# A change to a kernel

A Trainium2 kernel in Tile. Each change is traced through the code before it is run; then its result is given, and at the end why.

## The inputs

The reference program's inputs, by name, type and shape:

~~~text
x: float32 [16, 128, 512]
ctx_1024: float32 [16, 2048, 512]
L0_xattn_wq: float32 [512, 512]
L0_xattn_bq: float32 [512]
L0_xattn_wk: float32 [512, 512]
L0_xattn_bk: float32 [512]
L0_xattn_wv: float32 [512, 512]
L0_xattn_bv: float32 [512]
L0_xattn_wo: float32 [512, 512]
L0_xattn_bo: float32 [512]
L0_attn_in_proj_w: float32 [2048, 512]
L0_attn_conv_w: float32 [1024, 4]
L0_attn_conv_b: float32 [1024]
L0_attn_x_proj_w: float32 [64, 1024]
L0_attn_dt_proj_w: float32 [1024, 32]
L0_attn_dt_proj_b: float32 [1024]
L0_attn_A_log: float32 [1024, 16]
L0_attn_D: float32 [1024]
L0_attn_out_proj_w: float32 [512, 1024]
L0_attn_mlp_w1: float32 [2048, 512]
L0_attn_mlp_b1: float32 [2048]
L0_attn_mlp_w2: float32 [512, 2048]
L0_attn_mlp_b2: float32 [512]
L0_attn_norm1_w: float32 [512]
L0_ffn_cond: float32 [4, 2048, 256]
L0_ffn_mask: float32 [4, 2048]
L0_ffn_W_shared: float32 [512, 512]
L0_ffn_W_expert: float32 [512, 512]
L0_ffn_W_gate: float32 [512, 7]
L0_ffn_bias: float32 [512]
~~~

## The kernel

This version passes the check below. Parts that the changes do not touch are left out, as marked.

~~~python
from contextlib import ExitStack
import concourse.bass as bass
import concourse.tile as tile
from concourse import mybir
from concourse._compat import with_exitstack
from concourse.masks import make_identity
FP = mybir.dt.float32
AF = mybir.ActivationFunctionType
ALU = mybir.AluOpType
AX = mybir.AxisListType
PSUM = bass.MemoryType.PSUM
DRAM = bass.MemoryType.DRAM
P = 128
B, NQ, D, S = 16, 128, 512, 2048
H, HD = 16, 32
KC = D // P
SB = S // 512
DI, DS, DTR = 1024, 16, 32
EC = DI // P
DFF = 2048
FC = DFF // P
GB = 2
GT = GB * NQ
WS = 6
MB = 2
MT = MB * NQ
NE = 7
NH = 4
@with_exitstack
def perceiver_layer(ctx: ExitStack, tc: tile.TileContext, a: dict, out: bass.AP):
    nc = tc.nc
    const = ctx.enter_context(tc.tile_pool(name="const", bufs=1))
    dram = ctx.enter_context(tc.tile_pool(name="dram", bufs=1, space=DRAM))
    ident = const.tile([P, P], FP, tag="ident", name="ident")
    make_identity(nc, ident)
    def const_in(name, shape):
        t = const.tile(shape, FP, tag=name, name=name)
        nc.gpsimd.dma_start(t, a[name])
        return t
    def row_in(pool, name):
        t = pool.tile([P, D], FP, tag=name, name=name)
        nc.gpsimd.dma_start(t, a[name].partition_broadcast(P))
        return t
    x1d = dram.tile([B, NQ, D], FP, tag="x1d", name="x1d")
    zd = [dram.tile([NQ, D], FP, tag=f"zd{b}", name=f"zd{b}") for b in range(B)]
    xnd = [dram.tile([NQ, D], FP, tag=f"xnd{b}", name=f"xnd{b}") for b in range(B)]
    bcd = [dram.tile([2 * DS, GT], FP, tag=f"bcd{g}", name=f"bcd{g}") for g in range(B // GB)]
    mv = const.tile([P, B, 2], FP, tag="mv", name="mv")
    rstd = const.tile([P, B], FP, tag="rstd", name="rstd")
    mvz = const.tile([P, B, 2], FP, tag="mvz", name="mvz")
    def moments(pool, dst, src):
        st = pool.tile([P, 6], FP, tag="st", name="st", bufs=4)
        nc.vector.bn_stats(st, src)
        nc.vector.bn_aggr(dst, st)
    def mean_square(pool, dst, m):
        for j in range(m.shape[1]):
            mean, var = m[:, j, 0:1], m[:, j, 1:2]
            nc.vector.tensor_scalar(dst[:, j : j + 1], mean, mean, var, ALU.mult, ALU.add)
    def root_first(pool, src, eps):
        n = src.shape[1]
        v, y, t = (pool.tile([P, MB], FP, tag=k, name=k)[:, 0:n] for k in ("rv", "ry", "rt"))
        nc.vector.tensor_scalar_add(v, src, eps)
        return v, y, t
    def root_second(v, y, t):
        nc.scalar.activation(y, v, AF.Ln)
        nc.scalar.activation(y, y, AF.Exp, scale=-0.5)
    def root_third(dst, v, y, t):
        for j in range(v.shape[1]):
            dj, vj, yj, tj = (x[:, j : j + 1] for x in (dst, v, y, t))
            nc.vector.tensor_scalar(tj, yj, yj, vj, ALU.mult, ALU.mult)
            nc.vector.tensor_scalar(tj, tj, -0.5, 1.5, ALU.mult, ALU.add)
            nc.vector.tensor_scalar(dj, yj, tj, None, ALU.mult)
    def inv_sqrt(pool, dst, src, eps):
        r = root_first(pool, src, eps)
        root_second(*r)
        root_third(dst, *r)
    NG = B // GB
    NU = B * SB * 4
    LAG = 22
    Z_GATES = (20, 22, 25, 34, 36, 38, 40, 50)
    NF = B // MB
    with ExitStack() as es:
        acon = es.enter_context(tc.tile_pool(name="acon", bufs=1))
        keep = es.enter_context(tc.tile_pool(name="keep", bufs=2))
        ssm = es.enter_context(tc.tile_pool(name="ssm", bufs=2))
        psum = es.enter_context(tc.tile_pool(name="psum", bufs=1, space=PSUM))
        att = es.enter_context(ExitStack())
        pool = att.enter_context(tc.tile_pool(name="att", bufs=2))
        es.enter_context(tc.manual_schedule())
        def acon_in(name, shape, src=None):
            t = acon.tile(shape, FP, tag=name, name=name)
            nc.gpsimd.dma_start(t, a[name] if src is None else src)
            return t
        banks = [psum.tile([P, 512], FP, tag=f"s{j}", name=f"bank{j}") for j in range(4)]
        avp = psum.tile([P, 4, P], FP, tag="av", name="avp")
        hst = psum.tile([P, NH // 2, GT], FP, tag="h0", name="hst")
        pa = psum.tile([P, 2, 256], FP, tag="pa", name="pa")
        pc = psum.tile([P, 2, 256], FP, tag="pc", name="pc")
# ... lines 99 to 103 left out
        nc.vector.tensor_scalar_mul(bq, bq, scale)
        ctx_t, kts, vts, qts, prs, pts, avs, stats, xts = ({} for _ in range(9))
        wfac, cfac, held = {}, {}, {}
        def heads(ps):
            return ps.rearrange("p (k q) -> p k q", q=P)
        def halves(ps):
            return ps.rearrange("p (k q) -> p k q", q=256)
        def load_ctx(g, names=("c00", "c10", "c11", "c01")):
            for n in names:
                j, c = int(n[1]), int(n[2])
                t = pool.tile(
                    [P, 2, 256], FP, tag=n, name=f"{n}_{g}", bufs=1 if n == "c01" else 2
                )
                nc.sync.dma_start(
# ... lines 118 to 123 left out
        def load_w(i, b):
            for c in range(KC):
                t = ssm.tile([P, KC, P], FP, tag="ws", name=f"wqo{i}_{b}_{c}", bufs=WS)
                if i == 0:
                    nc.sync.dma_start(t, a["wqkvo"][i][:, :, c * P : (c + 1) * P])
                else:
                    nc.sync.dma_start(t.rearrange("p a b -> p (a b)"), a["wqkvo"][i][:, c, :])
                wts_in[i, b, c] = t
        def load_x(b):
            t = keep.tile([P, D], FP, tag="x", name=f"x{b}", bufs=4)
            nc.sync.dma_start(t, a["x"][b])
            xts[b] = t
        def reload_x(b):
            t = keep.tile([P, D], FP, tag="x", name=f"xn{b}", bufs=4)
            nc.sync.dma_start(t, xnd[b])
            xts[b] = t
        def split(u):
            return u // 16, u // 4 % 4, u % 4
        FACTORS = {
# ... lines 143 to 150 left out
        def load_factors(of, i):
            for o, j, name in ((0, 0, "a11"), (0, 1, "a12"), (1, 1, "a22"), (1, 0, "s3")):
                t = pool.tile([P, 2, 256], FP, tag=of + name, name=of + name, bufs=1)
                nc.sync.dma_start(
                    t, a["wqkvo"][i][:, 2 * j : 2 * j + 2, o * 256 : (o + 1) * 256]
                )
                wfac[of, name] = t
        def weight_sums(of):
            a11, a12, a22, s3 = (wfac[of, n] for n in ("a11", "a12", "a22", "s3"))
            for n in ("s1", "s2", "s4"):
                wfac[of, n] = pool.tile([P, 2, 256], FP, tag=of + n, name=of + n, bufs=1)
            s1, s2, s4 = (wfac[of, n] for n in ("s1", "s2", "s4"))
            nc.vector.tensor_tensor(s1, s3, a22, ALU.add)
            nc.vector.tensor_tensor(s2, s1, a11, ALU.subtract)
            nc.vector.tensor_tensor(s3, a11, s3, ALU.subtract)
            nc.vector.tensor_tensor(s4, a12, s2, ALU.subtract)
        def ctx_sums(g, names):
            b11, b12, b21, b22 = (ctx_t[g, j, c] for j in range(2) for c in range(2))
            for n in names:
                t = pool.tile([P, 2, 256], FP, tag=n, name=f"{n}_{g}", bufs=1)
                cfac[g, n] = t
                x, y = {
                    "t1": lambda: (b12, b11),
                    "t2": lambda: (b22, cfac[g, "t1"]),
                    "t3": lambda: (b22, b12),
                    "t4": lambda: (b21, cfac[g, "t2"]),
                }[n]()
                nc.gpsimd.tensor_tensor(t, x, y, ALU.subtract)
        def product(of, g, i, ps):
            w, x = FACTORS[i]
            w, x = wfac[of, w], ctx_t[g, *x] if isinstance(x, tuple) else cfac[g, x]
            l, m = (w, x) if of == "k" else (x, w)
            for r in range(2):
                for kc in range(2):
                    nc.tensor.matmul(
                        ps[:, r, :],
                        l[:, kc, r * P : (r + 1) * P],
                        m[:, kc, :],
                        start=(i in (1, 2, 5) and r == 0 and kc == 0),
                        stop=(r == 1 and kc == 1),
                        skip_group_check=True,
                    )
        def k_sum(g, o, c, pc, x):
            for r in range(2):
                hg = 2 * o + r
                if (g, hg) not in kts:
                    kts[g, hg] = pool.tile(
                        [P, 512], FP, tag=f"kt{hg}", name=f"kt{g}_{hg}", bufs=1 + (hg == 3)
                    )
                t = kts[g, hg][:, c * 256 : (c + 1) * 256]
                if pc is None:
                    nc.scalar.activation(t, x[:, r, :], AF.Identity, bias=bk[:, hg : hg + 1])
                else:
                    nc.vector.scalar_tensor_tensor(
                        t, pc[:, r, :], bk[:, hg : hg + 1], x[:, r, :], ALU.add, ALU.add
                    )
        def v_sum(g, o, c, pc, x):
            t = pool.tile([P, 2, 256], FP, tag=f"v{o}{c}", name=f"v{g}_{o}{c}", bufs=1)
            vts[g, o, c] = t
            if pc is None:
                nc.scalar.copy(t, x)
            else:
                nc.vector.tensor_tensor(t, pc, x, ALU.add)
        sums = {"k": k_sum, "v": v_sum}
        def x_products(of, g, ph, pa, pc):
            for i, ps in (((1, pa), (2, pc)), ((7, pa), (5, pc)))[ph]:
                product(of, g, i, ps)
        def hold(key, g, pa, tag):
            t = pool.tile([P, 2, 256], FP, tag=tag, name=f"{tag}{key}{g}", bufs=1)
            nc.scalar.copy(t, pa)
            held[key] = t
        def x_sums(of, g, ph, pa, pc):
            sums[of](g, ph, ph, pc, held[of])
        def y_products(of, g, ph, pa, pc):
            for i, ps in (((6, pa),), ((3, pc), (4, pa)))[ph]:
                product(of, g, i, ps)
        def y_sums(of, g, ph, pa, pc, tag="u2"):
            if ph == 0:
                hold(of + "u2", g, pa, tag)
            else:
                sums[of](g, 0, 1, pc, held[of + "u2"])
                sums[of](g, 1, 0, None, pa)
        def scores(u):
            b, sb, hg = split(u)
            for j in range(4):
                rows = slice(j * HD, (j + 1) * HD)
                nc.tensor.matmul(
                    banks[j], qts[b][rows, hg, :], kts[u // 4, hg][rows, :], start=True, stop=True
                )
            del kts[u // 4, hg]
        def maxima(u):
            b, sb, hg = split(u)
            for j in range(4):
                nc.vector.tensor_reduce(
                    stats[b][0][j][:, sb, hg : hg + 1], banks[j], AX.X, ALU.max, negate=True
                )
        def exps(u):
            b, sb, hg = split(u)
            nm, sm = stats[b]
            pr = pool.tile([P, 4, 512], FP, tag="pr", name=f"pr{u}", bufs=1)
            for j in range(4):
                h = hg * 4 + j
                nc.scalar.activation(
                    pr[:, j, :],
                    banks[j],
                    AF.Exp,
                    bias=nm[j][:, sb, hg : hg + 1],
                    accum_out=sm[:, sb, h : h + 1],
                )
            prs[u] = pr
        def turn(u, i, bank):
            ps = heads(banks[bank])
            for j in range(4):
                nc.tensor.transpose(ps[:, j, :], prs[u][:, j, i * P : (i + 1) * P], ident)
            pT = pool.tile([P, 4, P], FP, tag="pT", name="pT", bufs=4)
            if i == 2 and u % 16 > 2:
                nc.vector.tensor_copy(pT, ps)
            else:
                nc.scalar.copy(pT, ps)
            pts[u, i] = pT
        def weighted(u):
            b, sb, hg = split(u)
            for i in range(4):
                for j in range(4):
# ... lines 275 to 286 left out
            if hg == 3:
                t = keep.tile([P, 4, P], FP, tag="avs", name=f"avs{b}_{sb}", bufs=4)
                nc.scalar.copy(t, avp)
                avs[b, sb] = t
        def moments_of(b):
            moments(keep, mv[:, b, :], xts[b])
            xts[b, "r"] = root_first(keep, mv[:, b, 1:2], 1e-5)
        def root_of(b):
            root_second(*xts[b, "r"])
        def normal(b):
            x = xts[b]
            root_third(rstd[:, b : b + 1], *xts.pop((b, "r")))
            xn = keep.tile([P, D], FP, tag="aT", name="xn", bufs=1)
            nc.vector.tensor_scalar(
                xn, x, mv[:, b, 0:1], rstd[:, b : b + 1], ALU.subtract, ALU.mult
            )
            nc.gpsimd.tensor_tensor(x, x, bo, ALU.add)
            xts[b, "n"] = xn
            nm = [keep.tile([P, SB, 4], FP, tag=f"nm{j}", name=f"nm{b}_{j}") for j in range(4)]
            sm = keep.tile([P, SB, H], FP, tag="sm", name=f"sm{b}")
            stats[b] = nm, sm
        def turned(b, ps):
            xn = xts.pop((b, "n"))
            for kc in range(KC):
                nc.tensor.transpose(heads(ps)[:, kc, :], xn[:, kc * P : (kc + 1) * P], ident)
            xnT = keep.tile([P, KC, P], FP, tag="fx", name="xnT")
            nc.vector.tensor_copy(xnT, heads(ps))
            xts[b, "t"] = xnT
        def queries(b, ps):
            xnT = xts.pop((b, "t"))
            for oc in range(KC):
                wq = wts_in.pop((0, b, oc))
                for kc in range(KC):
                    nc.tensor.matmul(
                        heads(ps)[:, oc, :],
                        wq[:, kc, :],
                        xnT[:, kc, :],
                        start=(kc == 0),
                        stop=(kc == KC - 1),
                    )
            qT = pool.tile([P, KC, P], FP, tag="qT", name=f"qT{b}")
            for oc in range(KC):
                nc.scalar.activation(
                    qT[:, oc, :],
                    heads(ps)[:, oc, :],
                    AF.Identity,
                    bias=bq[:, oc : oc + 1],
                    scale=scale,
                )
            qts[b] = qT
        def joined(b):
            parts, sm = stats[b]
            nm = keep.tile([P, SB, H], FP, tag="nm", name=f"nm{b}")
            for j in range(4):
                nc.vector.tensor_copy(
                    nm.rearrange("p s (k j) -> p s k j", j=4)[:, :, :, j], parts[j]
                )
            lo = keep.tile([P, 1, H], FP, tag="lo", name="lo")
            flat = lo.rearrange("p a h -> p (a h)")
            nc.vector.tensor_reduce(flat, nm.rearrange("p s h -> p h s"), AX.X, ALU.min)
            nc.vector.tensor_tensor(nm, lo.to_broadcast([P, SB, H]), nm, ALU.subtract)
            stats[b] = nm, sm, lo, flat
        def shares(b):
            nc.scalar.activation(stats[b][0], stats[b][0], AF.Exp)
        def joined_second(b):
            nm, sm, lo, flat = stats[b]
            nc.vector.tensor_tensor(sm, sm, nm, ALU.mult)
            nc.vector.tensor_reduce(flat, sm.rearrange("p s h -> p h s"), AX.X, ALU.add)
            nc.vector.reciprocal(lo, lo)
        def joined_third(b):
            nm, sm, lo, flat = stats[b]
            stats[b] = nm
            nc.vector.tensor_tensor(nm, nm, lo.to_broadcast([P, SB, H]), ALU.mult)
        fxs = {}
        def spread_out(b, sb):
            fx = keep.tile([P, H, HD], FP, tag="fx", name="fx")
            nc.gpsimd.tensor_copy(fx, stats[b][:, sb, :].unsqueeze(2).to_broadcast([P, H, HD]))
            fxs[b, sb] = fx.rearrange("p h d -> p (h d)")
        def scaled(b, sb, ps):
            fx = fxs.pop((b, sb))
            for hg in range(4):
                nc.tensor.transpose(heads(ps)[:, hg, :], fx[:, hg * P : (hg + 1) * P], ident)
            t = avs.pop((b, sb))
            if sb == 0:
                aT = keep.tile([P, KC, P], FP, tag="aT", name="aT", bufs=1)
                avs[b] = aT
                nc.vector.tensor_tensor(aT, t, heads(ps), ALU.mult)
            else:
                nc.vector.tensor_tensor(t, t, heads(ps), ALU.mult)
                nc.gpsimd.tensor_tensor(avs[b], avs[b], t, ALU.add)
        def out_proj(aT, b, ps):
            for kc in range(KC):
                wo = wts_in.pop((3, b, kc)).rearrange("p a b -> p (a b)")
                nc.tensor.matmul(ps, aT[:, kc, :], wo, start=(kc == 0), stop=(kc == KC - 1))
        def attended(b, ps):
            aT, x = avs.pop(b), xts[b]
            out_proj(aT, b, ps)
            nc.vector.tensor_tensor(x, x, ps, ALU.add)
            nc.sync.dma_start(x1d[b], x)
            moments_of(b)
        xproj = acon_in("xproj", [P, EC, DTR + 2 * DS])
        convw = acon_in("convw", [P, EC, 4])
# ... lines 389 to 394 left out
        def bt(t):
            return t.rearrange("p (b t) -> p b t", b=GB)
        def load_win(g, i):
            t = ssm.tile([P, KC, P], FP, tag="ws", name=f"win{g}_{i}", bufs=WS)
            nc.sync.dma_start(t, a["win"][i // 4][:, :, (i % 4) * P : (i % 4 + 1) * P])
            wts_in[g, i] = t
        def load_wout(g, i, ec):
            t = ssm.tile([P, KC, P], FP, tag="ws", name=f"wout{g}_{i}_{ec}", bufs=WS)
            nc.sync.dma_start(t.rearrange("p a b -> p (a b)"), a["wout"][:, ec, :])
            wts_in[g, i, ec] = t.rearrange("p a b -> p (a b)")
        def normed(b):
            x = xts[b]
            root_third(rstd[:, b : b + 1], *xts.pop((b, "r")))
            nc.vector.tensor_scalar(
                x, x, mv[:, b, 0:1], rstd[:, b : b + 1], ALU.subtract, ALU.mult
            )
        def z_turned(b, ps):
            g, i = divmod(b, GB)
            if i == 0:
                zTs[g] = ssm.tile([P, KC, GT], FP, tag="zT", name=f"zT{g}", bufs=1)
            for kc in range(KC):
                nc.tensor.transpose(heads(ps)[:, kc, :], xts[b][:, kc * P : (kc + 1) * P], ident)
            nc.sync.dma_start(xnd[b], xts.pop(b))
            nc.scalar.copy(zTs[g][:, :, i * NQ : (i + 1) * NQ], heads(ps))
        def in_proj(g, i, ps):
            w = wts_in.pop((g, i))
            for kc in range(KC):
                nc.tensor.matmul(
                    ps, w[:, kc, :], zTs[g][:, kc, :], start=(kc == 0), stop=(kc == KC - 1)
                )
        def x_part(g, ec, ps):
            ps = ps[:, 0:GT]
            in_proj(g, ec, ps)
            t = ssm.tile([P, GT], FP, tag="xa", name=f"xa{g}_{ec}", bufs=10)
# ... lines 429 to 431 left out
            for k in (2, 1, 0):
                s = 3 - k
                nc.vector.scalar_tensor_tensor(
# ... lines 435 to 438 left out
                    ALU.mult,
                    ALU.add,
                )
            xas[g, ec] = t
        def z_part(g, ec, ps):
            ps = ps[:, 0:GT]
            in_proj(g, EC + ec, ps)
            t = ssm.tile([P, GT], FP, tag="zs", name=f"zs{g}_{ec}", bufs=16)
            nc.scalar.copy(t, ps)
            zss[g, ec] = t
        def silu_first(g, ec, ts):
            v = ts[g, ec]
            t = ssm.tile([P, GT], FP, tag="sg", name="sg", bufs=4)
            nc.scalar.activation(t, v, AF.Abs)
            nc.scalar.activation(t, t, AF.Exp, scale=-1.0)
            nc.scalar.activation(t, t, AF.Ln, bias=1.0)
            sgs.append((v, t))
        def silu_second():
            for v, t in sgs:
                nc.vector.scalar_tensor_tensor(t, v, 0.0, t, ALU.min, ALU.subtract)
        def silu_third():
            for v, t in sgs:
                nc.scalar.activation(t, t, AF.Exp)
                nc.gpsimd.tensor_tensor(v, v, t, ALU.mult)
            sgs.clear()
        def x_proj(g, ps):
            ps = ps[0 : DTR + 2 * DS, 0:GT]
            for ec in range(EC):
                nc.tensor.matmul(
                    ps, xproj[:, ec, :], xas[g, ec], start=(ec == 0), stop=(ec == EC - 1)
                )
            nc.vector.tensor_copy(xd[0 : DTR + 2 * DS, :], ps)
            nc.sync.dma_start(bcd[g], xd[DTR : DTR + 2 * DS, :])
        def load_bc(t, base):
            if 0 <= t < 32 * NG:
                g, q = t // 32, t % 4
                x = ssm.tile([P, NH, GT], FP, tag=f"bc{base}", name=f"bc{t}_{base}")
                rows = bcd[g][base + q * NH : base + (q + 1) * NH, :]
                nc.sync.dma_start(
                    x.rearrange("p n t -> p (n t)"),
                    rows.rearrange("n t -> (n t)").partition_broadcast(P),
                )
                bcs[t, base] = x
        xd = ssm.tile([P, GT], FP, tag="xd", name="xd", bufs=1)
        dtw = ssm.tile([P, P], FP, tag="dtw", name="dtw", bufs=1)
        nc.vector.memset(xd, 0.0)
        nc.vector.memset(dtw, 0.0)
        def load_dtproj(ec):
            nc.sync.dma_start(dtw[0:DTR, :], a["dtproj"][:, ec * P : (ec + 1) * P])
        def dt_first(g, ec, ps):
            ps = ps[:, 0:GT]
            nc.tensor.matmul(ps, dtw, xd, start=True, stop=True)
            e = ssm.tile([P, GT], FP, tag="e", name="e", bufs=1)
            nc.scalar.activation(e, ps, AF.Abs, bias=dtb[:, ec : ec + 1])
            nc.scalar.activation(e, e, AF.Exp, scale=-1.0)
            dt = ssm.tile([P, GT], FP, tag="dt", name="dt")
            nc.vector.tensor_scalar(dt, ps, dtb[:, ec : ec + 1], 0.0, ALU.add, ALU.max)
            u = ssm.tile([P, GT], FP, tag="u", name="u", bufs=1)
            nc.gpsimd.tensor_scalar(u, e, 1.0, 1.0, ALU.mult, ALU.add)
            dts[g, ec] = dt, e, u
        def dt_second(g, ec):
            dt, e, u = dts[g, ec]
            nc.vector.scalar_tensor_tensor(e, u, 1.0, e, ALU.subtract, ALU.subtract)
            l = ssm.tile([P, GT], FP, tag="l", name="l", bufs=1)
            nc.scalar.activation(l, u, AF.Ln)
            dts[g, ec] = dt, e, l
        def dt_third(g, ec):
            dt, e, u = dts[g, ec]
            nc.gpsimd.tensor_tensor(dt, dt, e, ALU.subtract)
            nc.gpsimd.tensor_tensor(dt, dt, u, ALU.add)
            dx = ssm.tile([P, GT], FP, tag="dx", name="dx")
            nc.gpsimd.tensor_tensor(dx, dt, xas[g, ec], ALU.mult)
            dts[g, ec] = dt, dx
        def inputs(g, r):
# ... lines 513 to 515 left out
            for i in range(2):
                w = ssm.tile([P, NH // 2, GT], FP, tag="w", name=f"w{i}", bufs=4)
# ... lines 518 to 524 left out
        def states(g, r, i):
            return pc if i and 32 * (g + 1) + LAG + r >= NU - 2 else hst
        def anew(h):
            nc.vector.memset(h.rearrange("p n (b t) -> p (n b) t", b=GB)[:, :, 0:1], 0.0)
        def decays(g, r, i):
            ec, q = divmod(r, 4)
            dt, h = dts[g, ec][0], states(g, r, i)
            for k in range(NH // 2):
# ... lines 533 to 538 left out
                )
            if q == 0 and i == 1:
                x = xas[g, ec]
                nc.scalar.activation(x, x, AF.Copy, scale=dskip[:, ec : ec + 1])
        def scan(g, r, i):
            ec, q = divmod(r, 4)
            w, h = wts[g, r][i], states(g, r, i)
            flat = h.rearrange("p n t -> p (n t)")
            nc.vector.tensor_tensor_scan(
                flat, flat, w.rearrange("p n t -> p (n t)"), 0.0, ALU.mult, ALU.add
            )
            nc.vector.tensor_tensor(
                w, h, bcs[g * 32 + r, DS][:, i * NH // 2 : (i + 1) * NH // 2, :], ALU.mult
            )
            anew(h)
            if q == 0 and i == 0:
                ysum[g, ec] = w
            elif (q, i) == (0, 1):
                s = ssm.tile([P, 2, GT], FP, tag="ysum", name="ysum", bufs=1)
                nc.gpsimd.tensor_tensor(s, ysum[g, ec], w, ALU.add)
                ysum[g, ec] = s
            else:
                s = ysum[g, ec]
                nc.gpsimd.tensor_tensor(s, s, w, ALU.add)
            if (q, i) == (3, 1):
                y = ysum[g, ec][:, 0, :]
                nc.gpsimd.tensor_tensor(y, y, ysum[g, ec][:, 1, :], ALU.add)
                nc.gpsimd.tensor_tensor(y, y, xas[g, ec], ALU.add)
                nc.gpsimd.tensor_tensor(zss[g, ec], y, zss[g, ec], ALU.mult)
                del ysum[g, ec], xas[g, ec], dts[g, ec]
        def projected(g, i, ps):
            b = g * GB + i
            x = xts.pop(b)
            for ec in range(EC):
# ... lines 573 to 579 left out
                if ec + WS < EC:
                    load_wout(g, i, ec + WS)
            nc.vector.tensor_tensor(x, x, ps, ALU.add)
            moments(keep, mvz[:, b, :], x)
            if b // MB == NF - 1:
                xrs[b] = x
            else:
                nc.sync.dma_start(zd[b], x)
            done.add(b)
        fpool, fcs, xrs, hss, mTs, fTs, accs, stage, done = [], {}, {}, {}, {}, {}, {}, {}, set()
        wfs, free_banks = {}, []
        def open_ffn():
            p = es.enter_context(tc.tile_pool(name="ffn", bufs=1))
            fpool.append(p)
            def put_in(name, src, shape):
                t = p.tile(shape, FP, tag=name, name=name)
                nc.sync.dma_start(t, src)
                fcs[name] = t
            turned_pair(0)
            load_wf(0, 1, 0)
            put_in("b1", a["b1"], [P, FC])
            load_wf(0, 1, 1)
        def load_rows():
            for name in ("b2", "fbias"):
                fcs[name] = fpool[0].tile([P, D], FP, tag=name, name=name)
                nc.sync.dma_start(fcs[name], a[name].partition_broadcast(P))
            for name, n in (("wg", NE), ("wsh", D)):
                fcs[name] = fpool[0].tile([P, KC, n], FP, tag=name, name=name)
                nc.sync.dma_start(fcs[name], a[name])
        def load_wex():
            fcs["wex"] = fpool[0].tile([P, KC, D], FP, tag="wex", name="wex")
            nc.sync.dma_start(fcs["wex"], a["wex"])
        def flat(ps):
            return ps.rearrange("p k q -> p (k q)")
        def bank():
            return free_banks.pop(0)
        def give_back(*ps):
            free_banks.extend(ps)
        def seqs(m):
            return [(i, m * MB + i) for i in range(MB)]
        def load_wf(m, k, q):
            for i in range(2):
                t = fpool[0].tile([P, 1024], FP, tag="wf", name=f"wf{m}_{k}_{q}_{i}", bufs=6)
                if k == 1:
                    t = t.rearrange("p (a b) -> p a b", b=256)
                    nc.sync.dma_start(t, a["w1"][q][:, :, i * 256 : (i + 1) * 256])
                else:
                    t = t.rearrange("p (a b) -> p a b", b=512)
                    nc.sync.dma_start(t, a["w2"][:, q * 4 + i * 2 : q * 4 + i * 2 + 2, :])
                wfs[m, k, q, i] = t
        def load_normw():
            fcs["normw"] = acon.tile([P, D], FP, tag="bo", name="normw")
            nc.sync.dma_start(fcs["normw"], a["normw"].partition_broadcast(P))
        def load_z(m):
            for i, b in seqs(m):
                assert b in done
                if m:
                    xrs[b] = fpool[0].tile([P, D], FP, tag="xr", name=f"xr{b}", bufs=6)
                else:
                    xrs[b] = keep.tile([P, D], FP, tag="x", name=f"xr{b}", bufs=4)
                nc.sync.dma_start(xrs[b], zd[b])
        def load_x1(m):
            for i, b in seqs(m):
                stage[b, "x1"] = fpool[0].tile([P, D], FP, tag="x1", name=f"x1_{b}", bufs=2)
                nc.sync.dma_start(stage[b, "x1"], x1d[b])
        def small(name, shape):
            return keep.tile(shape, FP, tag=name, name=name, bufs=2)
        def z_norm(m):
            ms, r = small("ms", [P, MB]), small("rz", [P, MB])
            mean_square(keep, ms, mvz[:, m * MB : (m + 1) * MB, :])
            inv_sqrt(keep, r, ms, 1e-6)
            for i, b in seqs(m):
                nc.vector.scalar_tensor_tensor(
                    xrs[b], xrs[b], r[:, i : i + 1], fcs["normw"], ALU.mult, ALU.mult
                )
        def turned_in(src, b, key, ps=None):
            ps = bank() if ps is None else ps
            for kc in range(KC):
                nc.tensor.transpose(heads(ps)[:, kc, :], src[:, kc * P : (kc + 1) * P], ident)
            stage[b, key] = ps
        def x_turned(m, ii):
            for i in ii:
                b = m * MB + i
                turned_in(stage.pop((b, "xf")), b, "fT")
            for i in ii:
                b = m * MB + i
                fTs[b] = fpool[0].tile([P, KC, NQ], FP, tag=f"fT{i}", name=f"fT{b}")
                ps = stage.pop((b, "fT"))
                nc.vector.tensor_copy(fTs[b], heads(ps))
                give_back(ps)
        def turned_pair(m):
            t = fpool[0].tile([P, KC, MT], FP, tag="mT", name=f"mT{m}")
            mTs[m] = t
            for i, b in seqs(m):
                copy = nc.vector.tensor_copy if i else nc.scalar.copy
                ps = stage.pop((b, "mT"))
                copy(t[:, :, i * NQ : (i + 1) * NQ], heads(ps))
                give_back(ps)
        def hidden(m, q):
            ps = [bank(), bank()]
            for j in range(4):
                w = wfs[m, 1, q, j // 2]
# ... lines 682 to 690 left out
        def gelus(m, q):
            ps = stage.pop((m, q))
            t = fpool[0].tile([P, 4, MT], FP, tag="hs", name=f"hs{m}_{q}", bufs=4)
# ... lines 694 to 704 left out
        def second(m, q):
            if q == 0:
                accs[m] = [bank(), bank()]
            order = [(j, i) for j in range(4) for i in range(MB)]
            if q == 3:
                order.sort(key=lambda ji: ji[1])
            for j, i in order:
                nc.tensor.matmul(
                    accs[m][i],
                    hss[m, q][:, j, i * NQ : (i + 1) * NQ],
                    wfs[m, 2, q, j // 2][:, j % 2, :],
                    start=(q == 0 and j == 0),
                    stop=(q == 3 and j == 3),
                )
        def with_b2(m):
            for i, b in seqs(m):
                nc.gpsimd.tensor_tensor(xrs[b], xrs[b], fcs["b2"], ALU.add)
        def mlp_sum(m, ii):
            n = len(ii)
            mv2, r, ms = small("mv2", [P, n, 2]), small("r2", [P, n]), small("ms", [P, n])
            for j, i in enumerate(ii):
                x = xrs[m * MB + i]
                nc.vector.tensor_tensor(x, x, accs[m][i], ALU.add)
                give_back(accs[m][i])
                moments(keep, mv2[:, j, :], x)
            mean_square(keep, ms, mv2)
            inv_sqrt(keep, r, ms, 1e-6)
            stage[m, *ii, "r2"] = r
        def mlp_norm(m, ii):
            n, r = len(ii), stage.pop((m, *ii, "r2"))
            mv3, r3 = small("mv3", [P, n, 2]), small("r3", [P, n])
            for j, i in enumerate(ii):
# ... lines 737 to 740 left out
                )
                nc.vector.tensor_tensor(x, x, stage.pop((b, "x1")), ALU.add)
                moments(keep, mv3[:, j, :], x)
            inv_sqrt(keep, r3, mv3[:, :, 1], 1e-5)
            stage[m, *ii, "r3"] = mv3, r3
        def flat_tile(name):
            return fpool[0].tile([P, D], FP, tag="xf", name=name, bufs=4)
        def last_norm(m, ii):
            mv3, r3 = stage.pop((m, *ii, "r3"))
            for j, i in enumerate(ii):
                b = m * MB + i
                xf = flat_tile(f"xf{b}")
                nc.vector.tensor_scalar(
                    xf, xrs[b], mv3[:, j, 0:1], r3[:, j : j + 1], ALU.subtract, ALU.mult
                )
                nc.gpsimd.tensor_tensor(xrs[b], xrs[b], fcs["fbias"], ALU.add)
                stage[b, "xf"] = xf
        def gated(m, ii):
            n, ps = len(ii), stage.pop((m, *ii, "g"))
            pg = ps[:, 0 : n * 8].rearrange("p (i e) -> p i e", e=8)[:, :, 0:NE]
            gm, gs = small("gm", [P, n, 1]), small("gs", [P, n, 1])
# ... lines 762 to 768 left out
            nc.scalar.activation(sc[:, :, 0:NE], sc[:, :, 0:NE], AF.Exp)
            nc.vector.tensor_reduce(gs, sc[:, :, 0:NE], AX.X, ALU.add)
            nc.vector.reciprocal(gs, gs)
            nc.vector.tensor_tensor(
                sc[:, :, 0:NE], sc[:, :, 0:NE], gs.to_broadcast([P, n, NE]), ALU.mult
            )
            for j in range(n):
                nc.vector.max(top[:, j, :], sc[:, j, :])
            nc.vector.tensor_tensor(gs, top[:, :, 0:1], top[:, :, 1:2], ALU.add)
            nc.vector.reciprocal(gs, gs)
            nc.vector.tensor_tensor(
                top[:, :, 0:2], top[:, :, 0:2], gs.to_broadcast([P, n, 2]), ALU.mult
            )
            nc.vector.tensor_tensor(gs, top[:, :, 0:1], top[:, :, 1:2], ALU.add)
            for j, i in enumerate(ii):
                stage[m * MB + i, "gs"] = gs[:, j, :]
        def experts(m, ii, j):
            b = m * MB + ii[j]
            if j == 0:
                stage[m, *ii, "g"] = bank()
            pg = stage[m, *ii, "g"][:, j * 8 : j * 8 + NE]
            ps = [bank(), bank()]
            for t, w in zip(ps, ("wex", "wsh")):
                for kc in range(KC):
                    for o, x in ((t, w), (pg, "wg"))[: 2 if w == "wex" else 1]:
                        nc.tensor.matmul(
                            o,
# ... lines 796 to 801 left out
        def result(m, i):
            b = m * MB + i
            pe, psh = stage[b, "e"]
            r = flat_tile(f"res{b}")
            nc.vector.tensor_tensor(r, xrs[b], psh, ALU.add)
            give_back(psh)
            stage[b, "e"] = pe, r
        def result_last(m, i):
            b = m * MB + i
            pe, r = stage.pop((b, "e"))
            nc.vector.scalar_tensor_tensor(r, pe, stage.pop((b, "gs")), r, ALU.mult, ALU.add)
            give_back(pe)
            nc.sync.dma_start(out[b], r)
        units = []
        def unit(loads=(), pe=(), post=()):
            units.append(([*loads], [*pe], [*post], []))
        def call(f, *xs):
            return lambda: f(*xs)
        def turn_unit(m, loads):
            unit(
                loads,
                [call(z_norm, m)] + [lambda i=i, b=b: turned_in(xrs[b], b, "mT") for i, b in seqs(m)],
                [call(turned_pair, m)],
            )
        both = tuple(range(MB))
        def hidden_units(m):
            for q in range(4):
                unit([call(load_wf, m, 1, q)], [call(hidden, m, q)], [call(gelus, m, q)])
            if m:
                units[-4][2].append(call(mlp_norm, m - 1, both))
                units[-3][2].append(call(last_norm, m - 1, both))
                units[-1][1].insert(0, call(x_turned, m - 1, both))
        def expert_units(m):
            for i in both:
                unit((), [call(experts, m, both, i)], [call(result, m, i)])
            units[-1][2].append(call(gated, m, both))
            units[-1][2].extend(call(result_last, m, i) for i in both)
        def second_units(m):
            for q in range(4):
                unit([call(load_wf, m, 2, q)], [call(second, m, q)])
            units[-4][3].append(call(load_x1, m))
            units[-2][2].append(call(with_b2, m))
            if m < NF - 1:
                units[-1][2].append(call(mlp_sum, m, both))
        def feed(k):
            for f in (units[k + 2][0] if k + 2 < len(units) else ()):
                f()
            for f in (units[k + 1][3] if k + 1 < len(units) else ()):
                f()
            if k:
                for f in units[k - 1][2]:
                    f()
            if k < len(units):
                for f in units[k][1]:
                    f()
        for m in range(NF - 1):
            hidden_units(m)
            if m:
                expert_units(m - 1)
            second_units(m)
            if m < NF - 2:
                units[-4][3].append(call(load_z, m + 1))
                units[-3][2].append(call(z_norm, m + 1))
                units[-2][1].extend(
                    lambda i=i, b=b: turned_in(xrs[b], b, "mT") for i, b in seqs(m + 1)
                )
                units[-2][2].append(call(turned_pair, m + 1))
        units[0][0].clear()
        units[1][0].clear()
        feeds = len(units) - 1
        m = NF - 1
        units[-1][1].append(call(z_norm, m))
        turn_unit(m, ())
        units[-1][1].pop(0)
        hidden_units(m)
        second_units(m)
        for i in both:
            units[-1][1].extend(call(f, m, (i,)) for f in (mlp_sum, mlp_norm, last_norm))
        expert_units(m - 1)
        units[-1][1].insert(0, call(x_turned, m, (0,)))
        units[-1][1].append(call(x_turned, m, (1,)))
        for i in both:
            unit(
                (),
                [call(experts, m, (i,), 0)],
                [call(f, m, x) for f, x in ((gated, (i,)), (result, i), (result_last, i))],
            )
        late, after, inner, middle, loads, head, behind = ({} for _ in range(7))
        def put(where, u, f):
            where.setdefault(u, []).append(f)
        for b in range(B):
            s = 16 * b
            if b:
                put(loads, s - 8, lambda b=b: load_x(b))
                put(loads, s - 5, lambda b=b: load_w(0, b))
                put(inner, s - 7, lambda b=b: moments_of(b))
                put(middle, s - 6, lambda b=b: root_of(b))
                put(inner, s - 6, lambda b=b: normal(b))
                put(late, s - 5, lambda ps, b=b: turned(b, ps))
                put(late, s - 4, lambda ps, b=b: queries(b, ps))
            e = s + 16
            put(loads, e + 5, lambda b=b: load_w(3, b))
            put(inner, e - 1, lambda b=b: joined(b))
            put(middle, e, lambda b=b: shares(b))
            put(head, e + 1, lambda b=b: joined_second(b))
            put(head, e + 2, lambda b=b: joined_third(b))
            for sb in range(SB):
                put(inner, e + 2 + sb // 2, lambda b=b, sb=sb: spread_out(b, sb))
                put(late, e + 3 + sb // 2, lambda ps, b=b, sb=sb: scaled(b, sb, ps))
            put(late, e + 6, lambda ps, b=b: attended(b, ps))
            put(middle, e + 7, lambda b=b: root_of(b))
            put(inner, e + 7, lambda b=b: normed(b))
            put(late, e + 8, lambda ps, b=b: z_turned(b, ps))
        for g in range(NG):
            p = 32 * (g + 1)
            for ec in range(EC):
                put(loads, p + 8 + ec, lambda g=g, ec=ec: load_win(g, ec))
                put(loads, p + 8 + ec, lambda g=g, ec=ec: load_win(g, EC + ec))
                put(late, p + 9 + ec, lambda ps, g=g, ec=ec: x_part(g, ec, ps))
                put(late, p + 9 + ec, lambda ps, g=g, ec=ec: z_part(g, ec, ps))
                put(after, p + 10 + ec, lambda g=g, ec=ec: silu_first(g, ec, xas))
                put(after, p + Z_GATES[ec], lambda g=g, ec=ec: silu_first(g, ec, zss))
            put(late, p + 18, lambda ps, g=g: x_proj(g, ps))
            s = p + LAG
            for ec in range(EC):
                put(loads, s - 4 + 4 * ec, lambda ec=ec: load_dtproj(ec))
                put(behind, s - 3 + 4 * ec, lambda ps, g=g, ec=ec: dt_first(g, ec, ps))
                put(middle, s - 2 + 4 * ec, lambda g=g, ec=ec: dt_second(g, ec))
                put(inner, s - 2 + 4 * ec, lambda g=g, ec=ec: dt_third(g, ec))
            for i in range(GB):
                for ec in range(WS):
                    put(loads, s + 32 + 2 * i, lambda g=g, i=i, ec=ec: load_wout(g, i, ec))
                put(loads, s + 31 + 2 * i, lambda b=g * GB + i: reload_x(b))
                put(late, s + 33 + 2 * i, lambda ps, g=g, i=i: projected(g, i, ps))
        put(inner, NU - 3, lambda: anew(pc))
        put(loads, NU - 20, load_normw)
        put(loads, NU - 5, lambda: load_z(0))
        put(inner, NU - 3, lambda: z_norm(0))
        for i, b in seqs(0):
            put(late, NU - 1, lambda ps, b=b: turned_in(xrs[b], b, "mT", ps))
        load_x(0)
        load_factors("k", 1)
        load_ctx(0)
        load_factors("v", 2)
        load_w(3, -1)
        nc.scalar.preload_act_table_set("natural_log_exp_and_others")
        nc.scalar.activation(aneg, aneg, AF.Exp)
        nc.vector.tensor_scalar_mul(aneg, aneg, -1.0)
        bvx = keep.tile([P, KC, P], FP, tag="fx", name="bvx")
        nc.vector.tensor_copy(bvx, bv.unsqueeze(2).to_broadcast([P, KC, P]))
        ctx_sums(0, ("t1", "t2", "t3", "t4"))
        weight_sums("k")
        weight_sums("v")
        ways = (("k", pa, pc, "u2"), ("v", halves(banks[0]), halves(banks[1]), "u2v"))
        for ph in range(2):
            for of, sa, sc, tag in ways:
# ... lines 958 to 960 left out
            for of, sa, sc, tag in ways:
                y_products(of, 0, ph, sa, sc)
                y_sums(of, 0, ph, sa, sc, tag)
        ps = banks[2]
        out_proj(bvx, -1, ps)
        nc.vector.tensor_tensor(bo, bo, ps, ALU.add)
        load_w(0, 0)
        load_ctx(1)
        moments_of(0)
        root_of(0)
        normal(0)
        turned(0, banks[3])
        queries(0, banks[2])
        anew(hst)
        last = 32 * NG + LAG + 32 + 4
        fed = 0
        for u in range(last):
            live = u < NU
            g, r = divmod(u - 32 - LAG, 32)
            scans = 0 <= g < NG
            made, phase = divmod(u + 3, 4)
            makes = 0 < made < B * SB
            of, phase = ("k", "v")[phase // 2], phase % 2
            load_bc(u + 2 - 32 - LAG, 0)
            if u % 4 == 1 and made + 1 < B * SB:
                load_ctx(made + 1, ("c00", "c10", "c11"))
            if u % 4 == 2 and made + 1 < B * SB:
                load_ctx(made + 1, ("c01",))
            for f in loads.get(u, ()):
                f()
            if scans:
# ... lines 992 to 995 left out
                    fed += 1
            load_bc(u + 1 - 32 - LAG, DS)
            if u == NU + 1:
                load_rows()
            if live:
                scores(u)
            if 1 <= u <= NU:
                weighted(u - 1)
            if u == NU:
                att.close()
                give_back(flat(pa), banks[2], banks[1], flat(avp))
                open_ffn()
            if u == NU + 8:
                load_wex()
            for f in head.get(u, ()):
                f()
            if live:
                maxima(u)
            if makes:
                x_products(of, made, phase, pa, pc)
            if live:
                exps(u)
            if makes and u % 4 == 1:
                ctx_sums(made, ("t1", "t2"))
            if 0 <= u + 1 - 32 - LAG < 32 * NG:
                inputs(*divmod(u + 1 - 32 - LAG, 32))
            if makes and u % 4 == 1:
                ctx_sums(made, ("t3", "t4"))
            silu_third()
            if scans:
                scan(g, r, 0)
            if makes:
                hold(of, made, pa, "u1")
            if scans:
                decays(g, r, 1)
            if makes:
                x_sums(of, made, phase, pa, pc)
            after_turns = late.get(u, ())
            if live:
                for i in range(3 if after_turns else 4):
                    turn(u, i, i)
            if scans:
                scan(g, r, 1)
            for f in middle.get(u, ()):
                f()
            for i, f in enumerate(after_turns):
                ps = banks[(3 + i) % 4] if live else bank()
                f(ps)
                if not live:
                    give_back(ps)
            if live and after_turns:
                turn(u, 3, (3 + len(after_turns)) % 4)
            for f in behind.get(u, ()):
                ps = flat(pc) if makes else banks[2] if live else bank()
                f(ps)
                if not live:
                    give_back(ps)
            for f in after.get(u, ()):
                f()
            for f in inner.get(u, ()):
                f()
            if makes:
                y_products(of, made, phase, pa, pc)
                y_sums(of, made, phase, pa, pc)
            silu_second()
        while fed < len(units):
            feed(fed)
            fed += 1
        feed(fed)
def _layout(x, ctx_1024, **w):
    import numpy as np
    def rows(m):
        return m.reshape(-1, P, m.shape[1]).transpose(1, 0, 2)
    def chan(v):
        return v.reshape(-1, P).T
    def quarters(m):
        return np.stack([rows(m[:, i * 512 : (i + 1) * 512]) for i in range(4)])
    xa = {k[len("L0_xattn_") :]: v for k, v in w.items() if k.startswith("L0_xattn_")}
    sm = {k[len("L0_attn_") :]: v for k, v in w.items() if k.startswith("L0_attn_")}
    ff = {k[len("L0_ffn_") :]: v for k, v in w.items() if k.startswith("L0_ffn_")}
    arrays = {
        "x": x,
        "ctxT": ctx_1024.reshape(B, SB, 512, KC, P).transpose(0, 1, 4, 3, 2),
        "wqkvo": np.stack([rows(xa[k].T) for k in ("wq", "wk", "wv", "wo")]),
        "bq": chan(xa["bq"]),
        "bk": chan(xa["bk"]),
        "bv": xa["bv"],
        "bo": xa["bo"],
        "win": quarters(sm["in_proj_w"].T),
        "convw": rows(sm["conv_w"]),
        "convb": chan(sm["conv_b"]),
        "xproj": rows(sm["x_proj_w"].T),
        "dtproj": sm["dt_proj_w"].T,
        "dtb": chan(sm["dt_proj_b"]),
        "alog": rows(sm["A_log"]),
        "dskip": chan(sm["D"]),
        "wout": rows(sm["out_proj_w"].T),
        "w1": quarters(sm["mlp_w1"].T),
        "b1": chan(sm["mlp_b1"]),
        "w2": rows(sm["mlp_w2"].T),
        "b2": sm["mlp_b2"],
        "normw": sm["norm1_w"],
        "wsh": rows(ff["W_shared"].T),
        "wex": rows(ff["W_expert"].T),
# ... lines 1100 to 1103 left out
def kernel(**inputs):
# ... lines 1105 to 1110 left out
    for name, arr in laid.items():
        arrays[f"in_{name}_dram"] = arr
        args[name] = nc.dram_tensor(
            f"in_{name}_dram", arr.shape, mybir.dt.from_np(arr.dtype), kind="ExternalInput"
        ).ap()
    out = nc.dram_tensor("out_0_dram", (B, NQ, D), FP, kind="ExternalOutput").ap()
# ... lines 1117 to 1121 left out
~~~

## The check

Each version is built for the chip and then run in the instruction-level simulator with its race detector on. The run must end, and the outputs must be finite and agree with the reference within bounds. A version can fail by a data race, a semaphore race, a deadlock, NaN or inf, wrong values, a read of memory that it has not written, or a refusal by the build. The simulator fills memory that was never written with NaN and refuses most reads of bytes that still belong to an earlier tile. Tile gives a tile its slot at its first write; tiles of one tag take their slots in the order in which the code first writes them, while other ready work may be reordered; a deadlock over slots is found when the kernel is built.

## Change 1, to the kernel above

~~~diff
--- before.py
+++ after.py
@@ -341,6 +341,9 @@
                 nc.vector.tensor_copy(
                     nm.rearrange("p s (k j) -> p s k j", j=4)[:, :, :, j], parts[j]
                 )
+            stats[b] = nm, sm
+        def joined_first(b):
+            nm, sm = stats[b]
             lo = keep.tile([P, 1, H], FP, tag="lo", name="lo")
             flat = lo.rearrange("p a h -> p (a h)")
             nc.vector.tensor_reduce(flat, nm.rearrange("p s h -> p h s"), AX.X, ALU.min)
@@ -887,6 +890,7 @@
                 [call(f, m, x) for f, x in ((gated, (i,)), (result, i), (result_last, i))],
             )
         late, after, inner, middle, loads, head, behind = ({} for _ in range(7))
+        brief = set()
         def put(where, u, f):
             where.setdefault(u, []).append(f)
         for b in range(B):
@@ -894,24 +898,26 @@
             if b:
                 put(loads, s - 8, lambda b=b: load_x(b))
                 put(loads, s - 5, lambda b=b: load_w(0, b))
-                put(inner, s - 7, lambda b=b: moments_of(b))
-                put(middle, s - 6, lambda b=b: root_of(b))
-                put(inner, s - 6, lambda b=b: normal(b))
-                put(late, s - 5, lambda ps, b=b: turned(b, ps))
+                put(inner, s - 8, lambda b=b: moments_of(b))
+                put(middle, s - 7, lambda b=b: root_of(b))
+                put(inner, s - 7, lambda b=b: normal(b))
+                put(late, s - 6, lambda ps, b=b: turned(b, ps))
                 put(late, s - 4, lambda ps, b=b: queries(b, ps))
             e = s + 16
             put(loads, e + 5, lambda b=b: load_w(3, b))
-            put(inner, e - 1, lambda b=b: joined(b))
-            put(middle, e, lambda b=b: shares(b))
-            put(head, e + 1, lambda b=b: joined_second(b))
+            put(head, e, lambda b=b: joined(b))
+            put(inner, e, lambda b=b: joined_first(b))
+            put(middle, e + 1, lambda b=b: shares(b))
+            put(inner, e + 1, lambda b=b: joined_second(b))
             put(head, e + 2, lambda b=b: joined_third(b))
             for sb in range(SB):
-                put(inner, e + 2 + sb // 2, lambda b=b, sb=sb: spread_out(b, sb))
-                put(late, e + 3 + sb // 2, lambda ps, b=b, sb=sb: scaled(b, sb, ps))
+                put(inner, e + 2 + (sb + 1) // 2, lambda b=b, sb=sb: spread_out(b, sb))
+                put(late, e + 3 + (sb + 1) // 2, lambda ps, b=b, sb=sb: scaled(b, sb, ps))
             put(late, e + 6, lambda ps, b=b: attended(b, ps))
             put(middle, e + 7, lambda b=b: root_of(b))
             put(inner, e + 7, lambda b=b: normed(b))
             put(late, e + 8, lambda ps, b=b: z_turned(b, ps))
+            brief.add(e + 8)
         for g in range(NG):
             p = 32 * (g + 1)
             for ec in range(EC):
@@ -1031,20 +1037,27 @@
             if makes:
                 x_sums(of, made, phase, pa, pc)
             after_turns = late.get(u, ())
+            first = not after_turns or u in brief
             if live:
-                for i in range(3 if after_turns else 4):
+                for i in range(4 if first else 3):
                     turn(u, i, i)
             if scans:
                 scan(g, r, 1)
             for f in middle.get(u, ()):
                 f()
+            n = len(after_turns)
             for i, f in enumerate(after_turns):
-                ps = banks[(3 + i) % 4] if live else bank()
+                if not live:
+                    ps = bank()
+                elif u % 2 and makes and i == n - 1 and u not in behind:
+                    ps = flat(pc)
+                else:
+                    ps = banks[(3 + i + first) % 4]
                 f(ps)
                 if not live:
                     give_back(ps)
-            if live and after_turns:
-                turn(u, 3, (3 + len(after_turns)) % 4)
+            if live and not first:
+                turn(u, 3, (3 + n) % 4)
             for f in behind.get(u, ()):
                 ps = flat(pc) if makes else banks[2] if live else bank()
                 f(ps)
~~~

### Trace

1. Diff by hunk.
- `joined` is split. It now stops at `stats[b] = nm, sm`, and `joined_first` does the min and subtract (tags `lo`, `nm`).
- `brief = set()` is added.
- Schedule keys move. `moments_of` goes to s-8, `root_of` and `normal` to s-7, `turned` to s-6 (tags `rv/ry/rt`, `aT`, `fx`).
- `joined` goes to head e, `joined_first` to inner e, `shares` to middle e+1, `joined_second` to inner e+1.
- `spread_out` and `scaled` use `(sb + 1) // 2` (tags `fx`, `avs`, `aT`). `brief` gets e+8.
- The late block changes turn count and bank choice, and may use `flat(pc)`.

2. Does the split softmax join see each value in time? At u=e `head` runs before `maxima(u)`, and the last statistics of b come from `maxima(e-1)` and `exps(e-1)`. `exps(e)` unpacks `stats[b+1]`, a different key, so the two-tuple is not misread. The chain is then inner e (`lo`, the four-tuple), middle e+1 (`shares` reads `stats[b][0]`), inner e+1 (`joined_second`), head e+2 (`joined_third` sets `stats[b] = nm`) and inner e+2 (first `spread_out`). Within one unit head precedes middle and middle precedes inner. Every tuple has the arity its reader unpacks.

3. Slots for that chain, `keep` having two. `sm` of b is last read at e+1, `sm` of b+1 starts at e, and `sm` of b+2 starts at e+16. The `nm{j}` parts of b are read at e while b+1 writes the other slot. `nm` is read by `spread_out` up to e+4, and the next `nm` comes at e+16. These fit.

4. The `fx` tag, two slots. The offsets are sb 0,1,2,3 → 0,1,1,2. At e+2, fx0 takes slot A. At e+3, `scaled(0)` in late reads A, then inner writes fx1 to B and fx2 to A. At e+4, `scaled(1)` and `scaled(2)` read both, then inner writes fx3. At e+5, `scaled(3)` reads it, and `attended` is at e+6. Could fx2 wait on a later reader? No: its slot's reader, the transposes of `scaled(0)`, is coded earlier in the same unit. `xnT` occupies a slot from e+10 to `queries` at e+12, and the next fx0 is at e+18.

5. `avs` has four slots. `avs(b+1,0)` is written by `weighted(e+3)` at u=e+4, and the slot of `avs(b,0)` was last read at e+3 late. `avs(b+1,1)` comes at e+8 against a last read at e+4. `avs(b+1,3)` comes at e+16 against e+5. `aT` has one slot: the attention sum lives from e+3 to e+6, then `xn` from inner e+9 (s-7) to `turned` at e+10. No overlap.

6. The earlier normalisation. `load_x(b)` is in loads at s-8 and `moments_of(b)` is now inner at s-8, so the write is coded first. Could the load wait on a vector instruction behind `moments_of`? Take u mod 32 = 24. Live x tiles are the one about to be turned, the next one, and the second reloaded one (loaded at 23, used at 25). The fourth slot's tile was used by `projected` at 23, which is earlier code. No cycle forms. The `rv/ry/rt` set of `attended` ends with `normed` at inner e+7, and the new set starts at e+8 and ends at e+9.

7. Late bank choice. Let first be false. Turns 0,1,2 use banks 0,1,2, and late items use 3,0,1. Turn 3 uses `(3 + n) % 4`, which is 0, 1 or 2 for n = 1, 2, 3. That matches the old code when pc is not picked. In `brief` units (mod 16 = 8) n is 1: x/z parts are at p+9..p+16, `projected` at mod 32 = 23 and 25. Turns use banks 0..3 and `z_turned` uses `banks[4 % 4]`, bank 0. The `pT` copy of bank 0 is coded before it and Tile orders the pair. Turn 3 is not repeated because of `not first`, and `pT` has four slots, so nothing is lost.

8. Is `pc` free where late work takes it? `phase` is (u+3) % 4 and then `phase % 2`, so odd u gives phase 0. For phase 0 the products are 1→pa and 2→pc, `x_sums` reads pc, and `y_products` phase 0 is only `(6, pa)`. For phase 1, pc must survive from product 5 to product 3, the latter without start. The guard `u % 2` keeps late work out of those units. In odd units late work follows `x_sums` in code, so the overwrite is ordered behind its read.

9. Accumulation bits. The late matmuls and transposes change bits in pc's bank. The Trainium skill's PSUM page says a first matmul with its start flag clears the bits of the whole 2 KiB bank in the quadrants written. The next use of pc is product 5 at even u, with `start` at r=0, kc=0, so both halves begin fresh. Accumulation that crosses units is in pa, another bank, which the late code does not take while `live`.

10. Two takers of pc in one unit? `behind` keys are p+19+4·ec, and `u not in behind` keeps late work off pc there (u=51, 87). At u=89 `projected` alone takes it. Its matmul lines are partly left out; the printed `tensor_tensor(x, x, ps, ALU.add)` has the full 512 columns, which `flat(pc)` supplies. At u=19 `scaled(0)` takes it through `heads`, again 512 columns split into 4×128.

11. pc as scan state. `states` takes pc from u=254, after `anew(pc)` at inner 253. `makes` needs (u+3)//4 < 64, so it ends at u=252 and the last odd user is at most 251 (249, `projected`). At u=255 `makes` is false: the two `turned_in` calls get banks 3 and 0, turn 3 gets bank 1, and `behind` gets bank 2. `give_back` at 256 omits 0 and 3, consistent with those two staged tiles.

12. Tail. At u=256 `head` runs `joined(15)` after `att.close()`; its tiles are in `keep`. Its `scaled` calls fall at 259, 260, 260, 261, each taking and returning one of six banks. During the first FFN group at most four are held (two accumulators plus two of hidden or turned), so `bank()` still has one at 261. The feed rate is on left-out lines.

13. Weighing. No slot, tuple or bank conflict was found. The riskiest new access is late work writing `flat(pc)` while the Strassen accumulator lives there. The condition `u % 2 and makes ... u not in behind`, together with phase 0 at odd u, closes it. The forecast is that the version passes.

Verdict before the run: it passes the check (chance of passing: 90 in 100).

### Result

The version passed the check. It also gave the right result on a Trainium2 chip.

## Why change 1 passed

A near version deadlocked:

~~~text
DeadlockException: Deadlock detected!
Tile c11_7_2098 (needed by I-2099, InstDMACopy from kernel.py::117) is waiting for a slot of tag 'c11' of pool 'att' (bufs=2); all of that tag's slots are held by c11_5_1429, c11_6_1755.
Tile avs1_0_2019 (needed by I-2020, InstTensorCopy from kernel.py::289) is waiting for a slot of tag 'avs' of pool 'keep' (bufs=4); all of that tag's slots are held by avs0_0_673, avs0_1_993, avs0_2_1345, avs0_3_1684.
If the tiles on a line above must be live at the same time, raise bufs= for their tag or give some of them another tag.
  line 1130, in kernel: with tile.TileContext(nc) as tc:
~~~

From that version to this one:

~~~diff
--- before.py
+++ after.py
@@ -897,5 +897,5 @@
             s = 16 * b
             if b:
-                put(loads, s - 9, lambda b=b: load_x(b))
+                put(loads, s - 8, lambda b=b: load_x(b))
                 put(loads, s - 5, lambda b=b: load_w(0, b))
                 put(inner, s - 8, lambda b=b: moments_of(b))
@@ -909,9 +909,9 @@
             put(inner, e, lambda b=b: joined_first(b))
             put(middle, e + 1, lambda b=b: shares(b))
-            put(head, e + 2, lambda b=b: joined_second(b))
-            put(head, e + 3, lambda b=b: joined_third(b))
+            put(inner, e + 1, lambda b=b: joined_second(b))
+            put(head, e + 2, lambda b=b: joined_third(b))
             for sb in range(SB):
-                put(inner, e + 3 + sb // 2, lambda b=b, sb=sb: spread_out(b, sb))
-                put(late, e + 4 + sb // 2, lambda ps, b=b, sb=sb: scaled(b, sb, ps))
+                put(inner, e + 2 + (sb + 1) // 2, lambda b=b, sb=sb: spread_out(b, sb))
+                put(late, e + 3 + (sb + 1) // 2, lambda ps, b=b, sb=sb: scaled(b, sb, ps))
             put(late, e + 6, lambda ps, b=b: attended(b, ps))
             put(middle, e + 7, lambda b=b: root_of(b))
~~~

The tightest place is tag `avs` with `bufs=4`. By u=16 the tiles avs0_0 to avs0_3 fill it. avs1_0 is first written when `weighted(19)` runs at u=20, by `nc.scalar.copy(t, avp)`. The slot of avs0_0 comes free only after `scaled(0, 0)` reads it.

Here `put(late, e + 3 + (sb + 1) // 2, ...)` with e=16 puts that reader at u=19, one unit before the copy.

The near version had `put(late, e + 4 + sb // 2, ...)`, so the reader stood in late work at u=20, coded after `weighted`. In code order the copy waits for `scaled`. Its transposes follow the turns of u=20, those need `exps(20)`, and that stands behind the copy on ScalarE. The message names this state: avs1_0 waits while avs0_0 to avs0_3 hold the tag. Its c11_7 line concerns a load coded at u=21, so it is likely downstream.

Moving the reader to e+3 needs the factors at e+2. So `joined_second` goes to inner e+1, `joined_third` to head e+2 and the first `spread_out` to inner e+2.

The deciding rule comes from the code and the message: a tag's next tile must find a slot whose last reader does not itself wait for that tile. The ScalarE order is the written one, which `tc.manual_schedule()` fixes.

The trace in hindsight. Step 5 decided it: the write at e+4 against "last read at e+3 late" is the pair in the near version's message. The recount of slots, units and banks agrees, pc included: odd units are phase 0, and `behind` keys are all 3 mod 4. Step 12 rested on the left-out feed lines, and on `gelus`, for when banks return. Steps 8 to 10 touch left-out lines of `projected`. The pass settles the tail's bank supply and slot supply in this build, and the chip's result was right as well.

To carry over. When a softmax or scaling chain is rescheduled by units, compare for each full tag the unit and in-unit position of the oldest tile's last reader with the first write of the tile that needs its slot; a reader coded later in the same unit can close a cycle through an in-order engine.
